# A change to a kernel

A Trainium2 kernel in raw Bass. Each change is traced through the code before it is run; then its result is given, and at the end why.

## The inputs

From the reference program:

~~~python
kernel_name = 'mk_sandwich_d2_jaxref_r8_f052e8'
~~~

The reference program's inputs, by name, type and shape:

~~~text
L0_attn_x: float32 [1, 2048, 256]
L0_attn_q_w: float32 [256, 256]
L0_attn_k_w: float32 [256, 256]
L0_attn_v_w: float32 [256, 256]
L0_attn_q_b: float32 [256]
L0_attn_k_b: float32 [256]
L0_attn_v_b: float32 [256]
L0_attn_out_w: float32 [256, 256]
L0_attn_out_b: float32 [256]
L0_ffn_gate_w: float32 [16, 256]
L0_ffn_w_gate_up: float32 [16, 256, 352]
L0_ffn_w_down: float32 [16, 176, 256]
L0_ffn_shared_gate_up: float32 [256, 704]
L0_ffn_shared_down: float32 [352, 256]
L1_attn_w_qkv: float32 [256, 8192]
L1_attn_w_z: float32 [256, 4096]
L1_attn_w_b: float32 [256, 32]
L1_attn_w_a: float32 [256, 32]
L1_attn_conv_w: float32 [4, 8192]
L1_attn_dt_bias: float32 [32]
L1_attn_A_log: float32 [32]
L1_attn_norm_w: float32 [128]
L1_attn_w_out: float32 [4096, 256]
L1_ffn_gate_w: int32 [1024, 256]
L1_ffn_gate_scale: float32 [1024]
L1_ffn_up_w: int32 [1024, 256]
L1_ffn_up_scale: float32 [1024]
L1_ffn_down_w: int32 [256, 1024]
L1_ffn_down_scale: float32 [256]
~~~

## The kernel

This version passes the check below. Parts that the changes do not touch are left out, as marked.

~~~python
from contextlib import ExitStack
import concourse.bass as bass
from concourse import mybir
F32 = mybir.dt.float32
BF16 = mybir.dt.bfloat16
U32 = mybir.dt.uint32
I32 = mybir.dt.int32
ALU = mybir.AluOpType
ACT = mybir.ActivationFunctionType
AX = mybir.AxisListType
ds = bass.ds
P = 128
T = 2048
D = 256
NT = T // P
KD = D // P
LN_EPS = 1e-5
HEADS, DH = 16, 16
# ... lines 19 to 25 left out
ROUTED_TILES = (T * 2 - EXPERTS) // P + EXPERTS
# ... lines 27 to 31 left out
def flat(ap):
    names = "abcde"[: len(ap.shape) - 1]
    return ap.rearrange(f"p {' '.join(names)} -> p ({' '.join(names)})")
class Core:
    def __init__(self, nc, ctx):
        self.nc, self.ctx, self.n = nc, ctx, 0
# ... lines 38 to 41 left out
        self.identb = self.sb(ctx, "identb", [P, P], BF16)
        self.ones = self.sb(ctx, "ones_row", [1, P], F32)
        self.norm = {n: self.sem(ctx, "norm_" + n) for n in (
            "stats_done", "var_done", "rstd_done", "scaled", "added", "turned", "copied", "stored")}
        self.counted = dict.fromkeys(self.norm, 0)
    def sb(self, ctx, name, shape, dt):
        return ctx.enter_context(self.nc.sbuf_tensor(name, shape, dt))
    def ps(self, ctx, name, shape, dt=F32):
        return ctx.enter_context(self.nc.psum_tensor(name, shape, dt))
    def sem(self, ctx, name):
        return ctx.enter_context(self.nc.semaphore(name))
def setup(c, x_dram):
    nc = c.nc
    with ExitStack() as ctx:
        x_in = c.sem(ctx, "x_in")
        ident0 = c.sem(ctx, "ident_zeroed")
        ident1 = c.sem(ctx, "ident_made")
# ... lines 59 to 64 left out
        def _(pool):
# ... lines 66 to 68 left out
            pool.affine_select(out=c.ident[:, :], in_=c.ident[:, :], compare_op=ALU.not_equal, fill=1.0,
                               base=0, pattern=[[-1, P]], channel_multiplier=1).then_inc(ident1, 1)
            pool.wait_ge(ident1, 1)
            pool.tensor_copy(c.identb[:, :], c.ident[:, :])
def norm_phase(c, tag, add_branch, want_t=True, out_dram=None, normed=None):
    nc = c.nc
    rounds = (1 if add_branch else 0) + (1 if want_t else 0)
    with ExitStack() as ctx:
# ... lines 77 to 82 left out
        stats_done, var_done, rstd_done, scaled, added, turned, copied, stored = c.norm.values()
# ... lines 84 to 90 left out
        def _(dve):
            def normalise(src, r):
# ... lines 93 to 100 left out
                with dve.Fori(0, NT) as t:
                    dve.tensor_scalar(normed[:, ds(t, 1), :].rearrange("p a s -> p (a s)"),
                                      src[:, ds(t, 1), :].rearrange("p a s -> p (a s)"),
                                      mv[:, ds(t, 1), 0:1].rearrange("p a s -> p (a s)"), rstd[:, ds(t, 1)],
                                      ALU.subtract, ALU.mult).then_inc(scaled, 1)
# ... lines 106 to 131 left out
def transpose_tiles(c, block, src, dst, tp, ready, ready_base, turned, copied, was=0):
    @block.tensor
    def _(pe):
        for i in range(NT // 2):
# ... lines 136 to 143 left out
            last.then_inc(turned, 1)
    @block.scalar
    def _(act):
        for i in range(NT // 2):
            act.wait_ge(turned, was + i + 1)
            out = dst[:, :, 2 * i * P:(2 * i + 2) * P].rearrange("p k (j c) -> p j k c", j=2)
            act.activation(out, tp[i % 2][:, :, :, :], ACT.Copy).then_inc(copied, 1)
def qkv_phase(c, QT, KT, V, w_dram, bias_dram, rope_dram):
    nc = c.nc
    with ExitStack() as ctx:
        W = flat(c.Y[:, 0:6, :]).rearrange("p (k n) -> p k n", k=KD)
        bias = c.sb(ctx, "qkv_bias", [1, 3 * D], F32)
# ... lines 156 to 167 left out
        loaded = c.sem(ctx, "qkv_loaded")
        xs_free = c.sem(ctx, "xs_free")
        xs_ready = c.sem(ctx, "xs_ready")
        qkv_free = c.sem(ctx, "qkv_free")
        qkv_done = c.sem(ctx, "qkv_done")
        rope_step = c.sem(ctx, "rope_step")
        hi_done = c.sem(ctx, "hi_done")
        rest_done = c.sem(ctx, "rest_done")
        mid_done = c.sem(ctx, "mid_done")
        lo_done = c.sem(ctx, "lo_done")
        q_stacked = c.sem(ctx, "q_stacked")
        k_stacked = c.sem(ctx, "k_stacked")
        tp_done = c.sem(ctx, "stack_tp_done")
        tp_copied = c.sem(ctx, "stack_tp_copied")
        block = ctx.enter_context(nc.Block())
        @block.sync
        def _(sp):
            sp.dma_start(W, w_dram).then_inc(loaded, 16)
            sp.dma_start(bias[:, :], bias_dram).then_inc(loaded, 16)
# ... lines 187 to 195 left out
        def _(pe):
# ... lines 197 to 199 left out
            with pe.Fori(0, NT // 2) as i:
                for j in range(2):
# ... lines 202 to 209 left out
                    for s, stacked in ((0, q_stacked), (1, k_stacked)):
                        pe.wait_ge(stacked, t + 1)
                        for half in range(2):
                            pe.wait_ge(tp_copied, 4 * t + 2 * s + half + 1)
# ... lines 214 to 219 left out
        def _(act):
            act.sem_inc(tp_copied, 4)
            with act.Fori(0, NT // 2) as i:
                for j in range(2):
                    t = 2 * i + j
                    act.wait_ge(qkv_done, t + 1)
                    act.activation(V[:, ds(t, 1), :, :].rearrange("p a h d -> p (a h d)"), v_ps[j][:, 0:D],
                                   ACT.Copy).then_inc(xs_free, 1)
                    act.wait_ge(rest_done, 2 * t + 1)
                    act.activation(flat(hi), flat(rest), ACT.Copy).then_inc(hi_done, 1)
                    act.wait_ge(rest_done, 2 * t + 2)
                    act.activation(flat(mid), flat(rest), ACT.Copy).then_inc(mid_done, 1)
# ... lines 232 to 236 left out
                    for s, dst in ((0, QT), (1, KT)):
                        for half in range(2):
                            act.wait_ge(tp_done, 4 * t + 2 * s + half + 1 + 4)
                            act.activation(dst[0:SPLIT_ROWS, 8 * half:8 * half + 8, ds(t * P, P)],
                                           tp[2 * s + half][0:SPLIT_ROWS, :, :], ACT.Copy).then_inc(tp_copied, 1)
        @block.vector
        def _(dve):
            dve.sem_inc(qkv_free, 2)
            half = DH // 2
            dve.memset(KT[SPLIT_ROWS:SCORE_ROWS, :, :], 1.0)
            dve.wait_ge(loaded, 48)
            with dve.Fori(0, NT // 2) as i:
                for j in range(2):
# ... lines 250 to 256 left out
                    dve.tensor_tensor(rot[:, :, half:DH], src[:, :, 0:half], table(1, half, half),
                                      ALU.mult).then_inc(qkv_free, 1)
# ... lines 259 to 261 left out
                    dve.tensor_tensor(rest, rest, hi, ALU.subtract).then_inc(rest_done, 1)
                    dve.wait_ge(mid_done, t + 1)
                    dve.tensor_tensor(lo[:, :, :], rest, mid, ALU.subtract).then_inc(lo_done, 1)
# ... lines 265 to 270 left out
def attention_phase(c, QT, KT, V):
# ... lines 272 to 277 left out
    with ExitStack() as ctx:
# ... lines 279 to 290 left out
        s = {n: c.sem(ctx, n) for n in (
            "pad_set", "v_staged_sem", "ring_filled", "ring_read", "sc_done", "exp_done", "pv_done", "max_step",
# ... lines 293 to 321 left out
        def _(pe):
# ... lines 323 to 336 left out
            def scores(e, u):
# ... lines 338 to 340 left out
                if e:
                    pe.wait_ge(s["exp_done"], 2 * (e - 1) + u + 1)
# ... lines 343 to 346 left out
            def weigh(e):
                h, kt = divmod(e, NT)
                pe.wait_ge(s["exp_done"], 2 * e + 2)
# ... lines 350 to 393 left out
        def _(act):
            for t in range(LAST):
                e = t - LAG
                if 0 <= e < STEPS:
                    for u in range(2):
# ... lines 399 to 401 left out
                        act.activation(probs[:, e % 2, u * 2 * BQ:(u + 1) * 2 * BQ], flat(sc[u][:, :, :]),
                                       ACT.Exp, scale=float(DH) ** -0.5).then_inc(s["exp_done"], 1)
                if e >= NT and e % NT == 0:
# ... lines 405 to 407 left out
                    act.activation(out_sb[:, :], o_ps[:, :], ACT.Copy).then_inc(s["o_copied"], 1)
# ... lines 409 to 416 left out
        def _(sp):
            for h in range(HEADS):
                sp.wait_ge(s["max_copied"], h + 1)
                for part in range(MAX_ROWS):
                    row = SPLIT_ROWS + part
                    dst = QT[row:row + 1, h:h + 1, :].rearrange("r a (t c) -> r (a t) c", t=NT)
                    sp.dma_start(dst, max_t[part * NT:(part + 1) * NT, :]).then_inc(s["rows_in"], 16)
        @block.vector
        def _(dve):
            dve.memset(max_parts[:, MAX_ROWS:, :], 0.0)
            links = 2 * MAX_ROWS - 1
            def split_maxima(i):
# ... lines 429 to 432 left out
                if i:
                    dve.wait_ge(s["ring_filled"], number["rows", i - 1, 0] + 1)
                for part in range(MAX_ROWS - 1):
                    dve.tensor_copy(max_parts[:, part, :], neg_max[:, :]).then_inc(s["max_step"], 1)
                    dve.wait_ge(s["max_step"], links * i + 2 * part + 2)
                    dve.tensor_tensor(neg_max[:, :], neg_max[:, :], max_parts[:, part, :], ALU.subtract
                                      ).then_inc(s["max_step"], 1)
                    dve.wait_ge(s["max_step"], links * i + 2 * part + 3)
# ... lines 441 to 465 left out
def projection_phase(c, w_dram, bias_dram):
    nc = c.nc
    with ExitStack() as ctx:
        W = c.sb(ctx, "out_w", [P, KD, D], F32)
        bias = c.sb(ctx, "out_bias", [1, D], F32)
        ps = [c.ps(ctx, f"proj_ps{i}", [P, 512]) for i in range(2)]
        loaded = c.sem(ctx, "out_w_loaded")
        done = c.sem(ctx, "proj_done")
        copied = c.sem(ctx, "proj_copied")
        block = ctx.enter_context(nc.Block())
        @block.sync
        def _(sp):
            sp.dma_start(W[:, :, :], w_dram).then_inc(loaded, 16)
            sp.dma_start(bias[:, :], bias_dram).then_inc(loaded, 16)
        @block.tensor
        def _(pe):
            pe.wait_ge(loaded, 32)
            for t in range(NT):
# ... lines 484 to 488 left out
                pe.matmul(ps[t % 2][:, 0:D], c.ones[:, :], bias[:, :], start=False, stop=True).then_inc(done, 1)
        @block.scalar
        def _(act):
            for t in range(NT):
                act.wait_ge(done, t + 1)
                act.activation(c.Y[:, t, :], ps[t % 2][:, 0:D], ACT.Copy).then_inc(copied, 1)
def turn_phase(c, tag):
    with ExitStack() as ctx:
        tp = [c.ps(ctx, f"{tag}_tp{i}", [P, 2, KD, P]) for i in range(2)]
        turned = c.sem(ctx, f"{tag}_turned")
        copied = c.sem(ctx, f"{tag}_copied")
        block = ctx.enter_context(c.nc.Block())
        transpose_tiles(c, block, c.Y, c.XT, tp, None, 0, turned, copied)
def moe_phase(c, normed, a):
# ... lines 503 to 509 left out
    with ExitStack() as ctx:
# ... lines 511 to 516 left out
        before = f("before", [P, P])
# ... lines 518 to 551 left out
        s = {n: c.sem(ctx, "moe_" + n) for n in names}
        x_in = [c.sem(ctx, f"moe_x_in{i}") for i in range(AHEAD)]
        y_out = [c.sem(ctx, f"moe_y_out{i}") for i in range(4)]
        gathered = [c.sem(ctx, f"moe_gathered{i}") for i in range(GROUPS)]
# ... lines 556 to 565 left out
        def _(sp):
# ... lines 567 to 570 left out
            sp.dma_start(a["rows_dram"].rearrange("(n p) d -> p n d", p=P),
                         yo[0][:, :].unsqueeze(1).broadcast_to([P, ROUTED_TILES, D])).then_inc(s["zero_in"], 16)
# ... lines 573 to 691 left out
        def _(act):
            act.wait_ge(s["shifted"], 1)
            act.activation(flat(scores[:, :, :]), flat(logits[:, :, :]), ACT.Exp)
            act.activation(flat(top[:, :, :]), flat(top[:, :, :]), ACT.Exp).then_inc(s["exped"], 1)
            def copy_x(u):
# ... lines 697 to 700 left out
                act.activation(flat(xt[i % 2][:, :, :]), xt_ps[i % 2][:, 0:D], ACT.Copy).then_inc(s["x_copied"], 1)
            def copy_y(u):
# ... lines 703 to 711 left out
                act.activation(out, y_ps[n % 2][:, 0:D], ACT.Copy).then_inc(s["y_copied"], 1)
# ... lines 713 to 724 left out
        def _(dve):
            n = [0]
            def linked(ins):
                n[0] += 1
                ins.then_inc(s["link"], 1)
                dve.wait_ge(s["link"], n[0])
# ... lines 731 to 734 left out
            def running_sums(bufs, along):
                for i, step in enumerate((1, 2, 4, 8)):
                    src, dst = bufs[i % 2], bufs[(i + 1) % 2]
# ... lines 738 to 802 left out
def ffn_phase(c, wg_dram, wu_dram, wd_dram, gs_dram, us_dram, ds_dram):
# ... lines 804 to 806 left out
    with ExitStack() as ctx:
# ... lines 808 to 816 left out
        s = {n: c.sem(ctx, n) for n in (
# ... lines 818 to 823 left out
        def _(sp):
# ... lines 825 to 828 left out
            sp.dma_start(out_scale[:, :], ds_dram.broadcast_to([P, D])).then_inc(s["ffn_in"], 16)
# ... lines 830 to 863 left out
        def _(dve):
            dve.wait_ge(s["ffn_in"], 96)
            for i in range(3):
                dve.tensor_scalar(w[:, i, :], wq[:, i, :], ZERO_POINT, None, ALU.subtract
                                  ).then_inc(s["dequantised"], 1)
            with dve.Fori(0, NB // 2) as i:
                for j in range(2):
                    b = 2 * i + j
                    for m in range(FT):
# ... lines 873 to 875 left out
                        dve.scalar_tensor_tensor(ht[j][:, m, :], u_ps[m % 2][:, :], scale[:, 1, m:m + 1],
                                                 sg[m % 2][:, :], ALU.mult, ALU.mult).then_inc(s["hidden_done"], 1)
                    for q in range(B // P):
                        dve.wait_ge(s["ffn_y_done"], (B // P) * b + q + 1)
                        dve.tensor_tensor(c.Y[:, ds((B // P) * b + q, 1), :].rearrange("p a d -> p (a d)"),
                                          y_ps[q % 2][:, 0:D], out_scale[:, :], ALU.mult
                                          ).then_inc(s["ffn_y_free"], 1)
HK, HV, DK = 16, 32, 128
VH = HV // HK
KCONV = 4
QC = 4
QT_ = QC * P
NQ = NT // QC
NM = QC * VH
GM = NM // 2
CH = 2 + VH
BLK = 32
# ... lines 893 to 899 left out
N_QUADS = HK * NQ
N_CHUNKS = N_QUADS * QC
DEPTH = 4
SLOTS = 16
CONV = {8: [(0, 0)], 9: [(0, 1), (1, 0)], 10: [(0, 2), (1, 1)], 11: [(1, 2), (2, 0)], 12: [(2, 1)],
        13: [(3, 0), (2, 2)], 14: [(3, 1)], 15: [(3, 2)]}
CONV_NO = {step: i + 1 for i, step in enumerate(x for slot in sorted(CONV) for x in CONV[slot])}
N_CONV = len(CONV_NO)
FIRST_ROWS = range(BLK - 1, 11, -1)
# ... lines 909 to 924 stand in the diff
            sp.dma_start(W[:, :, :], a["w_ab"]).then_inc(s["ab_in"], 16)
# ... lines 926 to 931 stand in the diff
            def linked(ins):
                n[0] += 1
                ins.then_inc(s["masks_done"], 1)
                pool.wait_ge(s["masks_done"], n[0])
            for name in ("upto", "after", "ones"):
                linked(pool.memset(tab[name], 1.0))
            linked(pool.memset(tab["neg"], -30000.0))
            linked(pool.memset(tab["half"], 0.5))
            linked(pool.memset(tab["mhalf"], -0.5))
            linked(pool.memset(flat(tab["unit"]), 0.0))
            sel = lambda ap, pattern, base, mult, op: linked(pool.affine_select(
                out=ap, in_=ap, compare_op=op, fill=0.0, base=base, pattern=pattern, channel_multiplier=mult))
# ... lines 944 to 949 stand in the diff
                                          pattern=[[4, NM], [-1, BLK]], channel_multiplier=0))
        @block.tensor
        def _(pe):
            pe.wait_ge(s["ab_in"], 64)
            for t in range(NT):
                for k in range(KD):
# ... lines 956 to 966 stand in the diff
                ins.then_inc(s["act_link"], 1)
                act.wait_ge(s["act_link"], n)
            act.wait_ge(s["ab_in"], 64)
            linked(act.activation(bias[:, 1, :], bias[:, 1, :], ACT.Exp), 1)
            act.wait_ge(s["gate_link"], 3)
            linked(act.activation(flat(tmp[:, :, :]), flat(tmp[:, :, :]), ACT.Exp), 2)
# ... lines 973 to 980 stand in the diff
                ins.then_inc(s["gate_link"], 1)
                dve.wait_ge(s["gate_link"], n)
            heads = lambda ap: ap.unsqueeze(1).broadcast_to([P, NT, HV])
            dve.wait_ge(s["ab_done"], 1)
            for i in range(2):
                half = slice(8 * i, 8 * i + 8)
                dve.tensor_scalar(tab["nbeta"][:, half, :], ab[i][:, :, 0:HV], -1.0, None, ALU.mult)
                last = dve.tensor_tensor(y[:, half, :], ab[i][:, :, HV:2 * HV],
                                         bias[:, 0, :].unsqueeze(1).broadcast_to([P, 8, HV]), ALU.add)
            linked(last, 1)
            linked(dve.tensor_scalar(tmp[:, :, :], y[:, :, :], -1.0, None, ALU.mult), 2)
            linked(dve.tensor_tensor(tmp[:, :, :], tmp[:, :, :], y[:, :, :], ALU.min), 3)
            dve.wait_ge(s["act_link"], 4)
# ... lines 994 to 1012 stand in the diff
        tab["norm_w"] = f("norm_w", [P, 1])[:, :]
        tab["neg"] = f("neg", [P, P], BF16)[:, :]
# ... lines 1015 to 1020 stand in the diff
    nc = c.nc
    with ExitStack() as ctx:
        f = lambda name, shape, dt=F32: c.sb(ctx, "dl_" + name, shape, dt)
        weights = [f(f"weights{i}", [P, W_ALL]) for i in range(2)]
        raw = f("raw", [P, CH, KCONV - 1 + QT_])
        cv = f("conv", [P, CH, QT_])
        kq_ = [f(f"kq{i}", [P, 2, QT_]) for i in range(DEPTH)]
        kt_ = [f(f"k_tok{i}", [P, QC, DK]) for i in range(DEPTH)]
        vr_ = [f(f"v_scaled{i}", [P, QC, VH, DK]) for i in range(3)]
        attn_ = [f(f"attn{i}", [P, NM, P]) for i in range(DEPTH)]
        sn_ = [f(f"s{i}", [P, QC, VH]) for i in range(DEPTH)]
        snd_ = [f(f"s_decayed{i}", [P, QC, VH]) for i in range(DEPTH)]
        qe_ = [f(f"q_eps{i}", [P, QC]) for i in range(DEPTH)]
        zn_ = [f(f"z_gate{i}", [P, QC, VH, DK]) for i in range(2)]
        lm_ = [f(f"lm{i}", [P, NM, P]) for i in range(2)]
        W_ = [f(f"inverse{i}", [P, NM, P]) for i in range(2)]
        Yt = f("inverse_t", [P, NM, P])
        Z1 = f("merge32", [P, NM, BLK])
        Z2 = f("merge64", [P, NM, 2 * BLK])
# ... lines 1040 to 1046 stand in the diff
        norm_k = f("norm_k", [P, QC])
        rn = f("inv_nsq", [P, QC])
        S = f("state", [P, VH, DK])
        r0 = f("r", [P, VH, DK])
        v2 = f("v2", [P, VH, DK])
        v3 = f("v3", [P, VH, DK])
        tq = [f(f"q_state{i}", [P, VH, DK]) for i in range(2)]
        on = [f(f"core{i}", [P, VH, DK]) for i in range(2)]
        ms = [f(f"meansq{i}", [P, VH]) for i in range(2)]
        osc = [f(f"out_scale{i}", [P, VH]) for i in range(2)]
        gated = [f(f"gated{i}", [P, VH, DK]) for i in range(2)]
        gt = [f(f"gated_t{i}", [P, VH, P]) for i in range(2)]
        ra = c.ps(ctx, "rec_a", [P, 2, VH, DK])
        rb = c.ps(ctx, "rec_b", [P, 2, VH, DK])
        gy = c.ps(ctx, "gate_y_ps", [P, 2, VH * DK])
        PB = [c.ps(ctx, f"prep{i}", [P, 4, P]) for i in range(3)]
# ... lines 1063 to 1069 stand in the diff
        s = {n: c.sem(ctx, "dn_" + n) for n in names}
        block = ctx.enter_context(nc.Block())
        def proj_w(kh, k, lo, n):
            w = weights[kh % 2][:, 0:W_CONV].rearrange("p (k m) -> p k m", k=KD)
            return w[:, k, lo * DK:(lo + n) * DK]
        def tap(kh, m, k):
            return weights[kh % 2][:, W_CONV + KCONV * m + k:W_CONV + KCONV * m + k + 1]
        def w_out(kh):
            return weights[kh % 2][:, W_OUT:W_ALL].rearrange("p (h n) -> p h n", h=VH)
        def x_cols(k, q, lo, n):
            return c.XT[:, k, QT_ * q + lo:QT_ * q + lo + n]
        def head_of(quad):
            return divmod(quad, NQ)
        def per_head(ap):
            return ap.unsqueeze(2).broadcast_to([P, VH, DK])
        def quads_of(n):
            return [x if 0 <= x < N_QUADS else None for x in (n, n - 1, n - 2, n - 3)]
        def chunk_of(n, slot):
            return QC * (n - 3) + slot // 4 - QC // 2
        def is_chunk(g):
            return 0 <= g < N_CHUNKS
        PERIODS = range(N_QUADS + 4)
        @block.sync
        def _(sp):
            def weights_in(kh):
                if kh >= 2:
                    sp.wait_ge(s["y_done"], QC * NQ * (kh - 1))
                    sp.wait_ge(s["z_mm"], 2 * NQ * (kh - 1))
                    sp.wait_ge(s["conv_step"], N_CONV * NQ * (kh - 1))
                sp.dma_start(weights[kh % 2][:, :], a["w_delta"][kh, :, :]).then_inc(s[f"landed{kh % 2}"], 16)
            def blocks_out(p):
# ... lines 1101 to 1103 left out
                for d in range(BLOCKS):
                    rows = slice(BLK * d, BLK * (d + 1))
                    sp.dma_start(a["lm_dram"][:, d, :, :].rearrange("m j i -> j m i"), lm_[p % 2][rows, :, rows]
# ... lines 1107 to 1113 left out
            def blocks_in(i):
# ... lines 1115 to 1117 left out
                for cq in range(4):
                    dst = a["xs_dram"].rearrange("m d (c q) j -> q (m d) c j", q=4)[cq]
                    sp.dma_start(dst, Xs[BLK * cq:BLK * (cq + 1), :, :]).then_inc(s["x_out"], 16)
                sp.wait_ge(s["x_out"], 64 * (i + 1))
                if i:
                    sp.wait_ge(s["merge_mm"], 6 * i - 1)
                for d in range(BLOCKS):
# ... lines 1125 to 1130 stand in the diff
            for n in PERIODS:
# ... lines 1132 to 1137 stand in the diff
                    weights_in((n + 1) // NQ)
        @block.tensor
        def _(pe):
            def turn_kq(n, p, i):
                pe.wait_ge(s["silu_done"], 4 * p + 2)
                if i == 0:
                    pe.wait_ge(s["raw_done"], 5 * p + 5)
                elif n >= 3:
                    pe.wait_ge(s["z_done"], 2 * (n - 3) + 1)
                else:
                    pe.wait_ge(s["raw_done"], 5 * p + 3)
                for j in range(2):
                    for x in range(2):
                        last = pe.transpose(PB[i][:, 2 * j + x, :], kq_[p % DEPTH][:, x, (2 * i + j) * P:(2 * i + j + 1) * P],
# ... lines 1152 to 1158 stand in the diff
                    pe.wait_ge(s["raw_done"], 5 * p + 4)
# ... lines 1160 to 1166 stand in the diff
                pe.wait_ge(s["silu_done"], 4 * p + 4)
                if n >= 3:
                    pe.wait_ge(s["merge_out"], 7 * (n - 3) + 6 + i)
                for j in range(2):
                    for h in range(VH):
                        last = pe.transpose(IB[i][:, (2 * j + h) * P:(2 * j + h + 1) * P], cv[:, 2 + h, (2 * i + j) * P:(2 * i + j + 1) * P],
                                            c.ident[:, :])
                last.then_inc(s["tv_mm"], 1)
            def products(p, i):
                if i == 0:
                    pe.wait_ge(s["keys_done"], 4 * p + 4)
                else:
                    pe.wait_ge(s["exp_done"], 2 * p + 1)
                kq = kq_[p % DEPTH]
                for j in range(2):
                    cols = slice((2 * i + j) * P, (2 * i + j + 1) * P)
                    last = pe.matmul(PB[1 + i][:, 2 * j:2 * j + 2, :], kq[:, 0, cols], kq[:, :, cols], start=True, stop=True)
                last.then_inc(s["pr_mm"], 1)
            def project(n, m):
                kh, q = head_of(n)
                if q == 0:
                    pe.wait_ge(s[f"landed{kh % 2}"], 16 * (kh // 2 + 1))
                if m == 3:
                    pe.wait_ge(s["raw_done"], 5 * n + 2)
                elif n and m == 0:
                    pe.wait_ge(s["exp_done"], 2 * n)
                elif n:
                    pe.wait_ge(s["attn_done"], 2 * (n - 1) + m)
                bank = PB[m % 3]
                for k in range(KD):
                    last = pe.matmul(flat(bank[:, :, :]), proj_w(kh, k, m, 1), x_cols(k, q, 0, QT_), start=(k == 0),
                                     stop=(k == KD - 1))
                last.then_inc(s["f_mm"], 1)
            def project_z(n, i, u):
                kh, q = head_of(i)
                if n < N_QUADS:
                    pe.wait_ge(s["raw_done"], 5 * n + 3 + u)
                elif n == N_QUADS:
                    pe.wait_ge(s["attn_done"], 2 * (n - 1) + u + 1)
# ... lines 1206 to 1212 left out
            def turn_blocks(n, i):
                pe.wait_ge(s["y_in"], 64 * (i + 1))
                for b in range(2):
                    if n <= N_QUADS:
                        pe.wait_ge(s["vr_done"], 2 * (n - 1) + b + 1)
# ... lines 1218 to 1252 left out
            def state_products(g):
# ... lines 1254 to 1256 left out
                kq, cols = kq_[r % DEPTH], slice(ch * P, (ch + 1) * P)
# ... lines 1258 to 1285 left out
            def project_out(g):
                kh = g // (QC * NQ)
                pe.wait_ge(s["gt_copied"], g + 1)
                pe.wait_ge(s["w_scaled"], kh + 1)
# ... lines 1290 to 1294 left out
            for n in PERIODS:
                front, prep, merge, late = quads_of(n)
# ... lines 1297 to 1336 left out
        def _(act):
            def state_q(g):
                r, ch = divmod(g, QC)
                kh, q = head_of(r)
# ... lines 1341 to 1345 left out
            def copy_gated(g):
                act.wait_ge(s["gt_done"], g + 1)
                act.activation(flat(gt[g % 2][:, :, :]), gy[:, 0, :], ACT.Copy).then_inc(s["gt_copied"], 1)
            def mean_square(g):
# ... lines 1350 to 1356 left out
                act.activation(osc[g % 2][:, :], ms[g % 2][:, :], ACT.Identity, scale=1.0 / DK,
                               bias=qe_[r % DEPTH][:, ch:ch + 1]).then_inc(s["osc_in"], 1)
            def keys(p, i):
                act.wait_ge(s["tk_mm"], 2 * p + i + 1)
                bank = PB[i][:, :, :].rearrange("p (j x) d -> p j x d", x=2)
# ... lines 1362 to 1367 left out
                last.then_inc(s["keys_done"], 1)
                act.activation(kt_[p % DEPTH][:, 2 * i:2 * i + 2, :], bank[:, :, 0, :], ACT.Copy).then_inc(s["keys_done"], 1)
            def exponents(p, g):
                act.wait_ge(s["d_mm"], 2 * p + g + 1)
                act.activation(flat(attn_[p % DEPTH][:, GM * g:GM * g + GM, :]),
                               flat(PB[2 if g == 0 else 0][:, :, :]), ACT.Exp).then_inc(s["exp_done"], 1)
# ... lines 1374 to 1380 left out
            def projected(n, m):
                kh = n // NQ
                act.wait_ge(s["f_mm"], 4 * n + m + 1)
                bank = flat(PB[m % 3][:, :, :])
                if n and m >= 2:
                    act.wait_ge(s["tv_mm"], 2 * n)
                act.activation(raw[:, m, KCONV - 1:], bank, ACT.Copy)
                act.activation(cv[:, m, :], bank, ACT.Copy, scale=tap(kh, m, KCONV - 1)).then_inc(s["raw_done"], 1)
# ... lines 1389 to 1392 left out
            def silu_z(i, u):
                act.wait_ge(s["z_mm"], 2 * i + u + 1)
                if i >= 2:
                    act.wait_ge(s["gated_done"], QC * (i - 1))
# ... lines 1397 to 1403 left out
            def scale_out(kh):
                act.wait_ge(s[f"landed{kh % 2}"], 16 * (kh // 2 + 1))
                act.activation(w_out(kh), w_out(kh), ACT.Copy, scale=tab["norm_w"]).then_inc(s["w_scaled"], 1)
            act.wait_ge(s["zeroed"], 1)
            for n in PERIODS:
                front, prep, merge, late = quads_of(n)
                for slot in range(SLOTS):
# ... lines 1411 to 1424 left out
                    if merge is not None and slot == 11:
                        copy_blocks(merge)
                    if front is not None:
                        if slot == 4:
                            halo(front)
                        if slot == 6 and front % NQ == 2:
                            scale_out(front // NQ)
                        if slot in (5, 7, 9, 12):
                            projected(front, (5, 7, 9, 12).index(slot))
                        if slot == 13:
                            silu(front, 0)
                            silu(front, 1)
                    if merge is not None and slot == 14:
                        silu_z(merge, 0)
                    if front is not None and slot == 15:
                        silu(front, 2)
                        silu(front, 3)
        @block.gpsimd
        def _(pool):
            steps = [0]
            def solve_row(i):
                c0 = i // 4
                out = tmp[:, c0:NM, 0:i]
                pool.tensor_tensor(out, L[:, 0:i, i].unsqueeze(1).broadcast_to([P, NM - c0, i]),
                                   Xs[:, c0:NM, i:i + 1].broadcast_to([P, NM - c0, i]), ALU.mult
# ... lines 1450 to 1452 left out
                pool.tensor_tensor(Xs[:, c0:NM, 0:i], Xs[:, c0:NM, 0:i], out, ALU.add).then_inc(s["solve_step"], 1)
# ... lines 1454 to 1460 left out
                pool.wait_ge(s["solve_step"], steps[0])
                pool.wait_ge(s["l_in"], 64 * (p + 1))
            def flush_blocks():
                pool.tensor_scalar(Xs[:, :, :], Xs[:, :, :], GRID, GRID, ALU.add, ALU.subtract).then_inc(s["solve_step"], 1)
                steps[0] += 1
            def norm(p):
                pool.wait_ge(s["scal"], 4 * p + 1)
# ... lines 1468 to 1481 stand in the diff
            for n in PERIODS:
                front, prep, merge, late = quads_of(n)
                if merge is not None:
                    for i in LAST_ROWS:
                        solve_row(i)
                if is_chunk(chunk_of(n, 0)):
                    root(chunk_of(n, 0))
                if merge is not None:
# ... lines 1490 to 1497 stand in the diff
                    start_blocks(prep)
                for i in FIRST_ROWS:
                    if i == ROOT_ROW and is_chunk(chunk_of(n, 8)):
                        root(chunk_of(n, 8))
                    if prep is not None:
                        solve_row(i)
                if is_chunk(chunk_of(n, 12)):
                    root(chunk_of(n, 12))
        @block.vector
        def _(dve):
            def residual(g):
                r, ch = divmod(g, QC)
                kh, q = head_of(r)
                dve.wait_ge(s["ks_done"], g + 1)
                for h in range(VH):
                    last = dve.scalar_tensor_tensor(r0[:, h, :], ra[:, 0, h, :],
                                                    tab["neg_decay"][:, QC * q + ch, VH * kh + h:VH * kh + h + 1],
                                                    vr_[r % 3][:, ch, h, :], ALU.mult, ALU.add)
                last.then_inc(s["r_done"], 1)
            def corrections(g):
                r, ch = divmod(g, QC)
                dve.wait_ge(s["u_done"], g + 1)
                dve.tensor_tensor(v3[:, :, :], rb[:, 0, :, :], per_head(snd_[r % DEPTH][:, ch, :]), ALU.mult
                                  ).then_inc(s["v_done"], 1)
                dve.tensor_tensor(v2[:, :, :], rb[:, 0, :, :], per_head(sn_[r % DEPTH][:, ch, :]), ALU.mult
                                  ).then_inc(s["v_done"], 1)
            def new_state(g):
                r, ch = divmod(g, QC)
                kh, q = head_of(r)
                dve.wait_ge(s["chunk_mm"], 2 * g + 1)
                for h in range(VH):
                    last = dve.scalar_tensor_tensor(S[:, h, :], S[:, h, :],
                                                    tab["chunk_decay"][:, QC * q + ch, VH * kh + h:VH * kh + h + 1],
                                                    ra[:, 0, h, :], ALU.mult, ALU.subtract)
# ... lines 1532 to 1535 left out
            def gate(g):
                r, ch = divmod(g, QC)
# ... lines 1538 to 1548 left out
            def key_norms(p):
                dve.wait_ge(s["keys_done"], 4 * p + 3)
# ... lines 1551 to 1554 left out
            def key_scales(p):
                kh, q = head_of(p)
                tiles, heads = slice(QC * q, QC * (q + 1)), slice(VH * kh, VH * (kh + 1))
                dve.wait_ge(s["scal"], 4 * p + 2)
                dve.tensor_tensor(sn_[p % DEPTH][:, :, :], tab["nbeta"][:, tiles, heads],
                                  rn[:, :].unsqueeze(2).broadcast_to([P, QC, VH]), ALU.mult).then_inc(s["scal"], 1)
                dve.wait_ge(s["scal"], 4 * p + 3)
                dve.tensor_tensor(snd_[p % DEPTH][:, :, :], sn_[p % DEPTH][:, :, :], tab["decay_after"][:, tiles, heads],
                                  ALU.mult).then_inc(s["scal"], 1)
            def flush(p, g):
                dve.wait_ge(s["exp_done"], 2 * p + g + 1)
                part = flat(attn_[p % DEPTH][:, GM * g:GM * g + GM, :])
                dve.tensor_scalar(part, part, TINY, TINY, ALU.max, ALU.subtract).then_inc(s["flushed"], 1)
            def scale_v(p, i):
                dve.wait_ge(s["tv_mm"], 2 * p + i + 1)
                dve.wait_ge(s["norm_done"], p + 1)
                dve.tensor_tensor(vr_[p % 3][:, 2 * i:2 * i + 2, :, :],
                                  IB[i][:, :].rearrange("p (c h d) -> p c h d", c=2, h=VH),
                                  norm_k[:, 2 * i:2 * i + 2].unsqueeze(2).unsqueeze(3).broadcast_to([P, 2, VH, DK]),
                                  ALU.mult).then_inc(s["vr_done"], 1)
            def lower(p, i):
                dve.wait_ge(s["pr_mm"], 2 * p + i + 1)
# ... lines 1577 to 1586 left out
            def weigh(p, i):
                part = attn_[p % DEPTH][:, GM * i:GM * i + GM, :].rearrange("p (j h) d -> p j h d", j=2)
                qk = PB[1 + i][:, :, :].rearrange("p (j x) d -> p j x d", x=2)[:, :, 1, :]
                dve.wait_ge(s["lm_done"], 2 * p + i + 1)
                dve.tensor_tensor(part, part, qk.unsqueeze(2).broadcast_to([P, 2, VH, P]), ALU.mult
                                  ).then_inc(s["attn_done"], 1)
            def convolve(n, m, k):
                kh = n // NQ
# ... lines 1595 to 1598 left out
                dve.scalar_tensor_tensor(cv[:, m, :], raw[:, m, k:k + QT_], tap(kh, m, k), cv[:, m, :],
                                         ALU.mult, ALU.add).then_inc(s["conv_step"], 1)
# ... lines 1601 to 1604 left out
            def merged32_left(i):
                dve.wait_ge(s["merge_mm"], 6 * i + 3)
                for b in range(2):
                    rows = slice(64 * b + 32, 64 * b + 64)
                    settle(Z1[rows, :, :], columns(IB[b], rows, BLK)).then_inc(s["merge_out"], 1)
            def merged32_right(i):
                W = W_[i % 2]
                dve.wait_ge(s["merge_mm"], 6 * i + 4)
                settle(W[0:32, :, 32:64], columns(IB[0], slice(0, 32), BLK)).then_inc(s["merge_out"], 1)
                settle(Yt[32:64, :, 0:32], columns(IB[0], slice(32, 64), BLK)).then_inc(s["merge_out"], 1)
                settle(W[64:96, :, 96:128], columns(IB[1], slice(64, 96), BLK)).then_inc(s["merge_out"], 1)
            def merged64_left(i):
                dve.wait_ge(s["merge_mm"], 6 * i + 5)
                settle(Z2[64:128, :, :], columns(IB[0], slice(64, 128), 64)).then_inc(s["merge_out"], 1)
            def merged64_right(i):
                dve.wait_ge(s["merge_mm"], 6 * i + 6)
                settle(W_[i % 2][0:64, :, 64:128], columns(IB[1], slice(0, 64), 64)).then_inc(s["merge_out"], 1)
# ... lines 1622 to 1625 left out
            for n in PERIODS:
                front, prep, merge, late = quads_of(n)
# ... lines 1628 to 1669 left out
def program(nc, a, out, only=None, upto=None):
    with ExitStack() as ctx:
        c = Core(nc, ctx)
        setup(c, a["x"])
        if only in (None, "attn"):
            norm_phase(c, "ln0", add_branch=False)
            with ExitStack() as attn:
                QT = c.sb(attn, "q_t", [P, HEADS, T], BF16)
# ... lines 1678 to 1686 left out
        if only in (None, "moe"):
            with ExitStack() as moe:
                rows = c.sb(moe, "moe_rows", [P, NT, D], F32)
# ... lines 1690 to 1697 left out
        if only in (None, "gdn"):
# ... lines 1699 to 1707 left out
def layout(inputs):
    import numpy as np
    def rows(w, parts):
# ... lines 1711 to 1715 left out
    out["out_w"] = rows(g["L0_attn_out_w"].T, KD)
    out["out_b"] = g["L0_attn_out_b"][None]
    inv = (1.0 / np.float32(10000.0) ** (np.arange(0, DH, 2, dtype=np.float32) / np.float32(DH))).astype(np.float32)
    angle = np.arange(T, dtype=np.float32)[:, None] * inv[None]
# ... lines 1720 to 1722 left out
    out["gate_w"] = rows(g["L0_ffn_gate_w"].T, KD)
# ... lines 1724 to 1729 left out
    kd = HK * DK
    w_qkv, w_z = g["L1_attn_w_qkv"], g["L1_attn_w_z"]
    conv, w_o = g["L1_attn_conv_w"], g["L1_attn_w_out"]
    heads = []
    for h in range(HK):
        cols = [slice(h * DK, (h + 1) * DK), slice(kd + h * DK, kd + (h + 1) * DK)]
        cols += [slice(2 * kd + (VH * h + j) * DK, 2 * kd + (VH * h + j + 1) * DK) for j in range(VH)]
        zcols = slice(VH * h * DK, VH * (h + 1) * DK)
        w = rows(np.concatenate([w_qkv[:, x] for x in cols] + [w_z[:, zcols]], 1), KD).reshape(P, -1)
        taps = np.stack([conv[:, x].T for x in cols], 1).reshape(P, -1)
        heads.append(np.concatenate([w, taps, rows(w_o[zcols], VH).reshape(P, -1)], 1))
    out["w_delta"] = np.stack(heads)
    out["w_ab"] = rows(np.concatenate([g["L1_attn_w_b"], g["L1_attn_w_a"]], 1), KD)
# ... lines 1743 to 1745 left out
    out["ffn_g"] = rows(g["L1_ffn_gate_w"].T, KD).reshape(P, -1)
    out["ffn_u"] = rows(g["L1_ffn_up_w"].T, KD).reshape(P, -1)
    out["ffn_d"] = rows(g["L1_ffn_down_w"].T, FT).reshape(P, -1)
    out["ffn_gs"] = np.ascontiguousarray(g["L1_ffn_gate_scale"].reshape(FT, P).T)
    out["ffn_us"] = np.ascontiguousarray(g["L1_ffn_up_scale"].reshape(FT, P).T)
    out["ffn_ds"] = g["L1_ffn_down_scale"][None]
    return out
def kernel(**inputs):
    import concourse.bacc as _bacc
    from concourse.bass_utils import run_bass_kernel_spmd as _run
    nc = _bacc.Bacc("TRN2", target_bir_lowering=False, num_devices=1)
    arrays, aps = {}, {}
# ... lines 1758 to 1763 stand in the diff
        aps[name] = nc.dram_tensor(name, (ROUTED_TILES * P, D), F32).ap()
    out = nc.dram_tensor("out_0", (T, D), F32, kind="ExternalOutput").ap()
    program(nc, aps, out)
    r = _run(nc, [arrays], core_ids=[0])
    return r.results[0]["out_0"].reshape(1, T, D)
~~~

## The check

Each version is built for the chip and then run in the instruction-level simulator with its race detector on. The run must end, and the outputs must be finite and agree with the reference within bounds. A version can fail by a data race, a semaphore race, a deadlock, NaN or inf, wrong values, a read of memory that it has not written, or a refusal by the build. The simulator fills memory that was never written with NaN and refuses most reads of bytes that still belong to an earlier tile.

## Change 1, to the kernel above

~~~diff
--- before.py
+++ after.py
@@ -909,16 +909,23 @@
 LAST_ROWS = range(11, 0, -1)
 ROOT_ROW = 22
 SOLVE_STEPS = 2 + 2 * (BLK - 1)
+PARTS_G = 3
+DECAY_ROWS = PARTS_G * (1 + GM)
 def delta_tables(c, tab, a):
     nc = c.nc
     with ExitStack() as ctx:
         W = c.sb(ctx, "w_ab", [P, KD, 2 * HV], F32)
         bias = c.sb(ctx, "gate_bias", [P, 2, HV], F32)
+        g = c.sb(ctx, "gate_g", [P, NT, HV], F32)
+        parts = c.sb(ctx, "gate_parts", [P, NT, PARTS_G, HV], BF16)
+        turned = c.sb(ctx, "gate_parts_t", [PARTS_G * HV, T], BF16)
         y = c.sb(ctx, "gate_y", [P, NT, HV], F32)
         tmp = c.sb(ctx, "gate_tmp", [P, NT, HV], F32)
         ab = [c.ps(ctx, f"ab_ps{i}", [P, NT // 2, 2 * HV]) for i in range(2)]
         sums = [c.ps(ctx, f"sum_ps{i}", [P, NT, HV]) for i in range(3)]
-        s = {n: c.sem(ctx, n) for n in ("ab_in", "ab_done", "gate_link", "act_link", "summed", "masks_done")}
+        turn_ps = c.ps(ctx, "gate_turn", [P, T], BF16)
+        s = {n: c.sem(ctx, n) for n in ("ab_in", "ab_done", "gate_link", "act_link", "summed", "masks_done",
+                                        "parts_turned", "parts_copied", "parts_out")}
         block = ctx.enter_context(nc.Block())
         @block.sync
         def _(sp):
@@ -926,6 +933,14 @@
             sp.dma_start(bias[:, 0, :], a["dt_bias"].broadcast_to([P, HV])).then_inc(s["ab_in"], 16)
             sp.dma_start(bias[:, 1, :], a["a_log"].broadcast_to([P, HV])).then_inc(s["ab_in"], 16)
             sp.dma_start(tab["norm_w"], a["norm_w"]).then_inc(s["ab_in"], 16)
+            sp.wait_ge(s["parts_copied"], 2)
+            for part in range(PARTS_G):
+                for h in range(VH):
+                    rows = (part * VH + h) * HK
+                    dst = a["sums_dram"][:, :, h, part, :].rearrange("(k q) c i -> k (q c) i", k=HK)
+                    sp.dma_start(dst, turned[rows:rows + HK, :].rearrange("k (t i) -> k t i", t=NT)
+                                 ).then_inc(s["parts_out"], 16)
+            sp.wait_ge(s["parts_out"], 16 * PARTS_G * VH)
         @block.gpsimd
         def _(pool):
             n = [0]
@@ -944,6 +959,12 @@
             sel(tab["upto"], [[1, P]], 0, -1, ALU.is_ge)
             sel(tab["after"], [[-1, P]], 0, 1, ALU.is_gt)
             sel(tab["neg"], [[-1, P]], 0, 1, ALU.is_gt)
+            for i in range(2):
+                linked(pool.memset(tab[f"own{i}"], 1.0))
+                linked(pool.memset(tab[f"sums{i}"], -1.0))
+                cols = tab[f"sums{i}"].rearrange("r (a m) c -> r a m c", m=GM)
+                for base, step, mult in ((-3, -3, 1), (5, 3, -1)):
+                    sel(cols, [[0, QC // 2], [step, GM], [0, P]], base, mult, ALU.is_ge)
             for cq in range(4):
                 rows = tab["unit"][BLK * cq:BLK * (cq + 1), :, :]
                 linked(pool.affine_select(out=rows, in_=rows, compare_op=ALU.not_equal, fill=1.0, base=cq,
@@ -956,11 +977,16 @@
                     last = pe.matmul(ab[t // 8][:, t % 8, :], c.XT[:, k, t * P:(t + 1) * P], W[:, k, :],
                                      start=(k == 0), stop=(k == KD - 1))
             last.then_inc(s["ab_done"], 1)
-            pe.wait_ge(s["masks_done"], 14)
+            pe.wait_ge(s["masks_done"], 22)
             pe.wait_ge(s["gate_link"], 7)
             for i, m in enumerate(("upto", "after", "ones")):
-                last = pe.matmul(flat(sums[i][:, :, :]), tab[m], flat(tab["g"]), start=True, stop=True)
+                last = pe.matmul(flat(sums[i][:, :, :]), tab[m], flat(g[:, :, :]), start=True, stop=True)
             last.then_inc(s["summed"], 1)
+            pe.wait_ge(s["gate_link"], 14)
+            for t in range(NT):
+                last = pe.transpose(turn_ps[0:PARTS_G * HV, t * P:(t + 1) * P],
+                                    parts[:, t, :, :].rearrange("p a b -> p (a b)"), c.identb[:, :])
+            last.then_inc(s["parts_turned"], 1)
         @block.scalar
         def _(act):
             def linked(ins, n):
@@ -973,8 +999,13 @@
             linked(act.activation(flat(tab["nbeta"]), flat(tab["nbeta"]), ACT.Exp), 3)
             linked(act.activation(flat(tmp[:, :, :]), flat(tmp[:, :, :]), ACT.Ln, bias=1.0), 4)
             act.wait_ge(s["summed"], 1)
-            for i, name in enumerate(("neg_decay", "decay_after", "chunk_decay")):
-                linked(act.activation(flat(tab[name]), flat(sums[i][:, :, :]), ACT.Exp), 5 + i)
+            linked(act.activation(flat(tab["decay_after"]), flat(sums[1][:, :, :]), ACT.Exp), 5)
+            linked(act.activation(flat(tab["chunk_decay"]), flat(sums[2][:, :, :]), ACT.Exp), 6)
+            act.wait_ge(s["gate_link"], 9)
+            linked(act.activation(flat(tab["neg_decay"]), flat(sums[0][:, :, :]), ACT.Exp), 7)
+            act.wait_ge(s["parts_turned"], 1)
+            half = slice(0, T // 2)
+            act.activation(turned[:, half], turn_ps[0:PARTS_G * HV, half], ACT.Copy).then_inc(s["parts_copied"], 1)
         @block.vector
         def _(dve):
             def linked(ins, n):
@@ -994,19 +1025,29 @@
             linked(dve.scalar_tensor_tensor(y[:, :, :], y[:, :, :], 0.0, tmp[:, :, :], ALU.max, ALU.add), 4)
             dve.tensor_scalar(tab["nbeta"], tab["nbeta"], 1.0, None, ALU.add)
             linked(dve.tensor_scalar(y[:, :, :], y[:, :, :], -1.0, None, ALU.mult), 5)
-            linked(dve.tensor_tensor(tab["g"], y[:, :, :], heads(bias[:, 1, :]), ALU.mult), 6)
+            linked(dve.tensor_tensor(g[:, :, :], y[:, :, :], heads(bias[:, 1, :]), ALU.mult), 6)
             linked(dve.reciprocal(tab["nbeta"], tab["nbeta"]), 7)
             linked(dve.tensor_scalar(tab["nbeta"], tab["nbeta"], -1.0, None, ALU.mult), 8)
+            dve.wait_ge(s["summed"], 1)
+            linked(dve.tensor_copy(tmp[:, :, :].rearrange("p t (h k) -> p t h k", h=VH),
+                                   sums[0][:, :, :].rearrange("p t (k h) -> p t h k", h=VH)), 9)
+            for part in range(PARTS_G - 1):
+                linked(dve.tensor_copy(parts[:, :, part, :], tmp[:, :, :]), 10 + 2 * part)
+                linked(dve.tensor_tensor(tmp[:, :, :], tmp[:, :, :], parts[:, :, part, :], ALU.subtract), 11 + 2 * part)
+            linked(dve.tensor_copy(parts[:, :, PARTS_G - 1, :], tmp[:, :, :]), 14)
             dve.wait_ge(s["act_link"], 7)
-            linked(dve.tensor_scalar(tab["neg_decay"], tab["neg_decay"], -1.0, None, ALU.mult), 9)
+            linked(dve.tensor_scalar(tab["neg_decay"], tab["neg_decay"], -1.0, None, ALU.mult), 15)
             dve.memset(tab["neg_decay"][:, 0, :], 0.0)
             dve.memset(tab["chunk_decay"][:, 0, :], 0.0)
             dve.tensor_scalar(tab["norm_w"], tab["norm_w"], -1.0, None, ALU.mult)
+            dve.wait_ge(s["parts_turned"], 1)
+            half = slice(T // 2, T)
+            dve.tensor_copy(turned[:, half], turn_ps[0:PARTS_G * HV, half]).then_inc(s["parts_copied"], 1)
 def delta_phase(c, a):
     with ExitStack() as outer:
         f = lambda name, shape, dt=F32: c.sb(outer, "t_" + name, shape, dt)
         tab = {}
-        for name in ("g", "nbeta", "neg_decay", "decay_after", "chunk_decay"):
+        for name in ("nbeta", "neg_decay", "decay_after", "chunk_decay"):
             tab[name] = f(name, [P, NT, HV])[:, :, :]
         for name in ("upto", "after", "ones"):
             tab[name] = f(name, [P, P])[:, :]
@@ -1015,6 +1056,9 @@
         tab["half"] = f("half", [P, QC])[:, :]
         tab["mhalf"] = f("mhalf", [P, VH])[:, :]
         tab["unit"] = f("unit", [P, NM, BLK])[:, :, :]
+        for i in range(2):
+            tab[f"own{i}"] = f(f"own{i}", [DECAY_ROWS, 2, P], BF16)[:, :, :]
+            tab[f"sums{i}"] = f(f"sums{i}", [DECAY_ROWS, NM, P], BF16)[:, :, :]
         delta_tables(c, tab, a)
         delta_heads(c, tab, a)
 def delta_heads(c, tab, a):
@@ -1040,7 +1084,6 @@
         L = f("blocks_l", [P, BLK, BLK])
         Xs = f("blocks_x", [P, NM, BLK])
         tmp = f("blocks_tmp", [P, NM, BLK])
-        gu = f("g_upto", [P, NM, P])
         junk = f("junk", [P, 12, DK], BF16)
         sumsq = f("sumsq", [P, 2, QC])
         nsq = f("nsq", [P, QC])
@@ -1063,7 +1106,7 @@
         IB = [c.ps(ctx, f"merge_ps{i}", [P, 4 * P]) for i in range(2)]
         names = ("landed0", "landed1", "y_done", "z_mm", "conv_step", "lm_done", "l_in", "lm_out",
                  "solve_step", "y_in", "x_out", "merge_mm", "zeroed", "silu_done", "z_done", "raw_done",
-                 "tk_mm", "gu_done", "keys_done", "d_mm", "exp_done", "tv_mm", "vr_done", "pr_mm", "attn_done",
+                 "tk_mm", "rows0", "rows1", "keys_done", "d_mm", "exp_done", "tv_mm", "vr_done", "pr_mm", "attn_done",
                  "f_mm", "merge_out", "yt_copied", "state_done", "ks_done", "r_done", "u_done", "v_done",
                  "tq_done", "chunk_mm", "gated_done", "y_added", "gt_done", "gt_copied", "w_scaled", "osc_in",
                  "scal", "norm_done", "root_done", "flushed")
@@ -1125,6 +1168,14 @@
                     rows = slice(BLK * d, BLK * (d + 1))
                     sp.dma_start(Yt[rows, :, rows], a["xs_dram"][:, d, :, :].rearrange("m c j -> c m j")
                                  ).then_inc(s["y_in"], 16)
+            def decay_rows(p):
+                if p >= 2:
+                    sp.wait_ge(s["d_mm"], 2 * (p - 1))
+                rows = a["sums_dram"][p, :, :, :, :]
+                sp.dma_start(tab[f"sums{p % 2}"][0:PARTS_G, :, :], rows.rearrange("c h a i -> a (c h) i")
+                             ).then_inc(s[f"rows{p % 2}"], 16)
+                sp.dma_start(tab[f"own{p % 2}"][PARTS_G:, :, :],
+                             rows.rearrange("(g c) h a i -> (c h a) g i", g=2)).then_inc(s[f"rows{p % 2}"], 16)
             sp.wait_ge(s["zeroed"], 1)
             for kh in range(2):
                 weights_in(kh)
@@ -1132,6 +1183,8 @@
                 front, prep, merge, late = quads_of(n)
                 if merge is not None:
                     blocks_in(merge)
+                if front is not None:
+                    decay_rows(front)
                 if prep is not None:
                     blocks_out(prep)
                 if n % NQ == NQ - 1 and n >= 2 * NQ - 1 and n + 1 < N_QUADS:
@@ -1152,7 +1205,7 @@
                                             c.ident[:, :])
                 last.then_inc(s["tk_mm"], 1)
             def decays(n, p, g):
-                pe.wait_ge(s["gu_done"], p + 1)
+                pe.wait_ge(s[f"rows{p % 2}"], 32 * (p // 2 + 1))
                 if g == 0 and n >= 3:
                     pe.wait_ge(s["z_done"], 2 * (n - 3) + 2)
                 elif g == 0:
@@ -1160,7 +1213,8 @@
                 else:
                     pe.wait_ge(s["keys_done"], 4 * p + 2)
                 bank = PB[2 if g == 0 else 0]
-                pe.matmul(flat(bank[:, :, :]), tab["after"], flat(gu[:, GM * g:GM * g + GM, :]), start=True, stop=False)
+                pe.matmul(flat(bank[:, :, :]), tab[f"own{p % 2}"][:, g, :], flat(tab[f"sums{p % 2}"][:, GM * g:GM * g + GM, :]),
+                          start=True, stop=False)
                 pe.matmul(bank[:, :, :], c.identb[:, :], tab["neg"].unsqueeze(1).broadcast_to([P, GM, P]),
                           start=False, stop=True).then_inc(s["d_mm"], 1)
             def turn_v(n, p, i):
@@ -1468,14 +1522,6 @@
                 if p:
                     pool.wait_ge(s["vr_done"], 2 * p)
                 pool.tensor_tensor(norm_k[:, :], nsq[:, :], tab["half"], ALU.pow).then_inc(s["norm_done"], 1)
-            def gates(n):
-                kh, q = head_of(n)
-                if n:
-                    pool.wait_ge(s["d_mm"], 2 * n)
-                gsl = tab["g"][:, QC * q:QC * (q + 1), VH * kh:VH * (kh + 1)].unsqueeze(3).broadcast_to([P, QC, VH, P])
-                mask = tab["upto"].unsqueeze(1).unsqueeze(1).broadcast_to([P, QC, VH, P])
-                pool.tensor_tensor(gu[:, :, :].rearrange("p (c h) i -> p c h i", c=QC), gsl, mask, ALU.mult
-                                   ).then_inc(s["gu_done"], 1)
             def root(g):
                 pool.wait_ge(s["osc_in"], 2 * g + 2)
                 pool.tensor_tensor(osc[g % 2][:, :], osc[g % 2][:, :], tab["mhalf"], ALU.pow).then_inc(s["root_done"], 1)
@@ -1490,8 +1536,6 @@
                     flush_blocks()
                 if prep is not None:
                     norm(prep)
-                if front is not None:
-                    gates(front)
                 if is_chunk(chunk_of(n, 4)):
                     root(chunk_of(n, 4))
                 if prep is not None:
@@ -1758,6 +1802,7 @@
     for name, arr in layout(inputs).items():
         arrays[f"in_{name}"] = arr
         aps[name] = nc.dram_tensor(f"in_{name}", arr.shape, mybir.dt.from_np(arr.dtype), kind="ExternalInput").ap()
+    aps["sums_dram"] = nc.dram_tensor("sums_dram", (N_QUADS, QC, VH, PARTS_G, P), BF16).ap()
     aps["lm_dram"] = nc.dram_tensor("lm_dram", (NM, BLOCKS, BLK, BLK), F32).ap()
     aps["xs_dram"] = nc.dram_tensor("xs_dram", (NM, BLOCKS, BLK, BLK), F32).ap()
     for name in ("rows_dram", "back_dram"):
~~~

### Trace

1. Hunks in order.
- Constants: PARTS_G = 3; GM = NM // 2 = 4, so DECAY_ROWS = 15.
- `delta_tables`: new SBUF `g`, `parts` [128,16,3,32] bf16, `turned` [96,2048] bf16; PSUM `turn_ps` [128,2048] bf16; three new semaphores.
- SP: waits `parts_copied` 2, six DMAs `turned` to `sums_dram`, waits `parts_out` 96.
- Pool: memsets of `own{i}`, `sums{i}`, two selects per `sums{i}`.
- PE: `masks_done` 14 becomes 22; 16 transposes into `turn_ps`.
- ACT: Exp order changed, `neg_decay` behind `gate_link` 9; copies the first half of `turn_ps`.
- DVE: `g` local; copies `sums[0]` to `tmp`, splits into three parts (links 9 to 14); copies the second half.
- `tab`: drops "g", adds `own{i}` [15,2,128], `sums{i}` [15,8,128].
- `gu`, `gu_done`, `gates` and its call removed; `rows0`, `rows1` added.
- SP `decay_rows(front)`: two DMAs per quad.
- PE `decays`: waits `rows`, new matmul operands.
- DRAM `sums_dram` (64,4,2,3,128).

2. Do the PSUM banks fit? `ab[i]` is 8·64·4 = 2048 B, two banks. `sums[i]` is 16·32·4 = 2048 B, three banks. `turn_ps` is 2048·2 = 4096 B, two banks. Seven of eight; the allocations of `Core` at lines 38 to 41 are left out.

3. Does `masks_done` reach 22? Memsets 3 + 4 = 7, selects 3, unit selects 4: the old 14. New: per i two memsets and two selects, 8 in all. Total 22, equal to the wait. Every Pool instruction is `linked`, so each select follows its memset's completion.

4. `gate_link` chain. Link 9 follows `dve.wait_ge(s["summed"], 1)`; parts 0 and 1 give 10, 11, 12, 13; the last copy gives 14; then 15. PE waits 14 before it reads `parts`. A cycle? PE's `summed` needs link 7; DVE link 9 needs `summed`; ACT link 7 needs gate link 9; DVE 15 needs ACT link 7; `parts_turned` needs gate link 14. Every wait looks back to an earlier event.

5. The Trainium skill, page "PSUM — Partial Sum Buffer", states that two engines on one bank and quadrant collide, reads against reads included. DVE reads `sums[0]` at link 9; ACT meanwhile reads `sums[1]` and `sums[2]`, other banks, and reads `sums[0]` only after `act.wait_ge(s["gate_link"], 9)`. For `turn_ps`, each half is 1024·2 = 2048 B: ACT takes the first bank, DVE the second, both after `parts_turned`. That increment sits on the last transpose, and the same page gives matmuls completion in program order. Its rule for 2-byte transposes (unit step, even runs, 4-byte start) holds with runs of 128 at t·256 B.

6. Reuse of `tmp`. ACT's Ln writes it (act link 4), DVE reads it at link 4, DVE overwrites at link 9; links order all three. `c.identb` is written in `setup`, an earlier block.

7. Two engines increment `parts_copied`; the sole wait is for 2, the full count, which needs both. SP's wait for 96 = 6·16 is likewise the full count.

8. Layout of the store. `tmp` column index is (h k) with source head k·2 + h, matching `VH * kh + h`. Row of `turned` = part·32 + h·16 + k; the code's `rows = (part * VH + h) * HK` gives 0, 16, ..., 80, last range 80:96. Destination quad = k·4 + q, as `divmod(quad, NQ)` has it; (q c) = tile t. Strides: c is 2·3·128 = 768, q is 3072 = 4·768, so the merge is uniform. Shapes [16,16,128] on both sides. The six DMAs cover all of `sums_dram`.

9. Loads in `decay_rows`. First DMA: "a (c h) i": h stride 384, c stride 768, giving [3,8,128] into `sums[0:3]`. Second: "(g c) h a i -> (c h a) g i" with g = 2, c = 2: strides a 128, h 384, c 768 merge to 12 rows; shape [12,2,128] into partitions 3 to 14. Row 3 + 3m + a holds part a of local matrix m = c·2 + h. Rows 0:3 of `own` keep 1.0; rows 3:15 of `sums` keep the mask.

10. The mask. Select one keeps where r − 3 − 3m ≥ 0; select two where 5 + 3m − r ≥ 0. So −1 remains on rows 3m+3 to 3m+5: m = 0 gives 3 to 5, m = 3 gives 12 to 14, matching step 9. `QC // 2` = 2 equals NM / GM. All 15 rows of both tables are written before any read.

11. Values. New: out[j,(m,i)] = S[i] − S[j], where S is the cumulative sum from `upto`. Old: sum over k of after[k,j]·g[k]·upto[k,i] = sum over j < k ≤ i, which is S[i] − S[j] for i ≥ j and 0 for i < j. For i < j the new value is positive, since g ≤ 0. Does Exp overflow? `neg` adds −30000 where partition > column, in the same accumulation group, before ACT reads. Overflow needs a decay sum near 30000 within 128 tokens, about 234 per token; the inputs are left out, and the printed lines show no such scale. Three bf16 parts carry roughly 24 bits, so the difference holds fp32-level error relative to |S|. On the diagonal the two terms cancel to within rounding.

12. Slot reuse. `decay_rows(p)` writes slot p % 2 after `d_mm` ≥ 2(p−1). `d_mm` rises twice per quad, so p = 2 waits 2 (quad 0 done), p = 33 waits 64 (quads to 31), p = 63 waits 124 (quads to 61). The increment rides on the second matmul, after the one that reads the tables. PE waits 32·(p//2+1): p = 0 gives 32, p = 2 gives 64, p = 63 gives 1024. Can quad p+2's DMAs fill quad p's count? They issue only after `decays(p)` has finished, so each wait sees the full total issued. For p = 0 and 1 the memsets and `parts_out` lie in the earlier block, with SP's wait at its end.

13. Deadlock? In period n, SP runs `blocks_in(n−2)`, then `decay_rows(n)`, which needs `decays(n−2)`. The consumers `key`, `products` and `lower` work on prep = n−1, so quad n−2's decays belong to period n−1 and need `decay_rows(n−2)` from period n−2. `decays(n)` in period n+1 needs SP past `blocks_in(n−2)`, whose waits are on merge work of period n or earlier. PE's slot schedule, lines 1297 to 1336, is left out.

14. Waits lost with `gates`: Pool's `d_mm` ≥ 2n. It guarded `gu`, now gone. Did it guard more? `start_blocks` waits `l_in`, `norm` waits `scal` and `vr_done`, `root` waits `osc_in`; each has its own wait. PE loses `gu_done`, which also implied Pool's progress through the earlier solve rows; `decays` writes PB banks, which GpSimd cannot touch, and keeps its `z_done`, `raw_done`, `keys_done` waits. Later readers of Pool data wait on `norm_done`, `root_done`, `solve_step` and `y_in`.

15. Operands and space. Matmul: bf16 by bf16, 15 rows from partition 0, 512 fp32 columns, one bank. The transpose is [128,96] into partitions 0:96. SBUF in the heads phase gains 2·(512 + 2048) = 5120 B and loses `gu` 4096 B and "g" 2048 B, a net fall.

16. No fault follows from the printed lines. The riskiest new access is the DMA rewrite of `own`/`sums` slot p % 2 under PE's reads, closed by `sp.wait_ge(s["d_mm"], 2 * (p - 1))`. Residual risks are accuracy of the subtraction and the omitted PE schedule. The version is expected to pass.

Verdict before the run: it passes the check (chance of passing: 77 in 100).

### Result

The version passed the check.

## Why change 1 passed

A near version failed with a data race:

~~~text
PsumBankConflict: PSUM bank conflict (core 0): Activation READ(sum_ps0) and the earlier DVE READ(sum_ps0) both use PSUM bank 2, partitions 0-31, and nothing orders them: the earlier instruction is DVE instruction #1943 and engine Activation is only synchronized with DVE instructions through #1941.
Prior Instruction I-14672 : DVE TensorCopy wait:S[summed]>=1 out=[dt.float32@gate_tmp_set:[[512, 128], [1, 512]]] in=[dt.float32@sum_ps0_set:[[512, 128], [32, 16], [1, 2], [2, 16]]]  update:S[gate_link]++1
[cut]
~~~

From that version to this one:

~~~diff
--- before.py
+++ after.py
@@ -1000,6 +1000,8 @@
             linked(act.activation(flat(tmp[:, :, :]), flat(tmp[:, :, :]), ACT.Ln, bias=1.0), 4)
             act.wait_ge(s["summed"], 1)
-            for i, name in enumerate(("neg_decay", "decay_after", "chunk_decay")):
-                linked(act.activation(flat(tab[name]), flat(sums[i][:, :, :]), ACT.Exp), 5 + i)
+            linked(act.activation(flat(tab["decay_after"]), flat(sums[1][:, :, :]), ACT.Exp), 5)
+            linked(act.activation(flat(tab["chunk_decay"]), flat(sums[2][:, :, :]), ACT.Exp), 6)
+            act.wait_ge(s["gate_link"], 9)
+            linked(act.activation(flat(tab["neg_decay"]), flat(sums[0][:, :, :]), ACT.Exp), 7)
             act.wait_ge(s["parts_turned"], 1)
             half = slice(0, T // 2)
~~~

The change gives `sums[0]` a second reader. VectorE now copies it into `tmp` after `dve.wait_ge(s["summed"], 1)`, at link 9, while ScalarE still reads it for the Exp into `neg_decay`. `sums[0]` is 16·32·4 = 2048 B per partition, one whole bank.

The Trainium skill, page "PSUM — Partial Sum Buffer", states that two engines on one bank and quadrant at once collide, reads against reads included, and that colliding readers mostly get wrong data. The message applies the same rule.

In the near version ScalarE's loop began with `neg_decay`, so it read `sums[0]` right after `act.wait_ge(s["summed"], 1)`, the same event that releases VectorE's copy. The message names that pair: Activation READ(sum_ps0) and DVE TensorCopy I-14672, bank 2, with ScalarE synchronized only through #1941 while the copy is #1943.

The passing version reads `sums[1]` and `sums[2]` first and reaches `sums[0]` only behind `act.wait_ge(s["gate_link"], 9)`, the count that the copy's completion posts. The loop was safe in the kernel before the change because no printed VectorE line read `sums[0]`.

The same rule is met for `turn_ps`: each half is 1024·2 = 2048 B, so the two engines take different banks. A run on the chip: not run.

The trace in hindsight. Step 5 decided it: it cited the bank rule and named `act.wait_ge(s["gate_link"], 9)`, the line whose absence broke the near version. No step's conclusion is found false, but step 13 misnames the consumers: the code has `keys`, not `key`, and the printed reader of the bank that `decays` writes, behind `d_mm`, is `exponents`. Step 16 ranked the DMA rewrite of `own`/`sums` as the riskiest access; the near run shows the shared read of `sums[0]` was the place that broke. Step 2 rested on the left-out allocations of `Core`, step 11 on unseen input scales, steps 13 and 14 on left-out schedule and wait lines. The pass settles, for the simulator and these inputs, the PSUM space, the Exp overflow, the accuracy of the three-part subtraction and the deadlock doubt.

To carry over. When a change adds a VectorE read of a PSUM bank and quadrant that ScalarE also reads, check that one read waits on the other's completion: a shared wait on the producing matmul releases both into the same bank, and two reads collide as well.
